# A change to a kernel

A Trainium2 kernel in raw Bass. Each change is traced through the code before it is run; then its result is given, and at the end why.

## The inputs

The reference program's inputs, by name, type and shape:

~~~text
L0_attn_x: float32 [8, 512, 128]
L0_attn_fw_Win: float32 [128, 512]
L0_attn_fw_convw: float32 [256, 4]
L0_attn_fw_convb: float32 [256]
L0_attn_fw_Wx: float32 [256, 40]
L0_attn_fw_Wdt: float32 [8, 256]
L0_attn_fw_bdt: float32 [256]
L0_attn_fw_Alog: float32 [256, 16]
L0_attn_fw_D: float32 [256]
L0_attn_fw_Wout: float32 [256, 128]
L0_attn_bw_Win: float32 [128, 512]
L0_attn_bw_convw: float32 [256, 4]
L0_attn_bw_convb: float32 [256]
L0_attn_bw_Wx: float32 [256, 40]
L0_attn_bw_Wdt: float32 [8, 256]
L0_attn_bw_bdt: float32 [256]
L0_attn_bw_Alog: float32 [256, 16]
L0_attn_bw_D: float32 [256]
L0_attn_bw_Wout: float32 [256, 128]
L0_attn_fwn_w: float32 [128]
L0_attn_fwn_b: float32 [128]
L0_attn_fin_w: float32 [128]
L0_attn_fin_b: float32 [128]
L0_attn_ff_W1: float32 [128, 256]
L0_attn_ff_b1: float32 [256]
L0_attn_ff_W2: float32 [256, 128]
L0_attn_ff_b2: float32 [128]
L0_ffn_w1_w: float32 [512, 128]
L0_ffn_w1_s: float32 [512]
L0_ffn_w2_w: float32 [512, 128]
L0_ffn_w2_s: float32 [512]
L0_ffn_h1_w: float32 [512, 512]
L0_ffn_h1_s: float32 [512]
L0_ffn_h2_w: float32 [512, 512]
L0_ffn_h2_s: float32 [512]
L0_ffn_w3_w: float32 [128, 512]
L0_ffn_w3_s: float32 [128]
L1_attn_wq: float32 [128, 1024]
L1_attn_wk_down: float32 [128, 64]
L1_attn_wv_down: float32 [128, 64]
L1_attn_wk_up: float32 [32, 128]
L1_attn_wv_up: float32 [32, 128]
L1_attn_wo: float32 [1024, 128]
L1_ffn_w_gate: float32 [128, 8]
L1_ffn_w1: float32 [8, 128, 256]
L1_ffn_w3: float32 [8, 128, 256]
L1_ffn_w2: float32 [8, 256, 128]
~~~

## The kernel

This version passes the check below. Parts that the changes do not touch are left out, as marked.

~~~python
import itertools
from contextlib import ExitStack
import numpy as np
import concourse.bass as bass
from concourse import mybir
F32 = mybir.dt.float32
BF16 = mybir.dt.bfloat16
U32 = mybir.dt.uint32
ALU = mybir.AluOpType
ACT = mybir.ActivationFunctionType
AX = mybir.AxisListType
P = 128
T = 512
TT = T // P
D = 128
DI = 256
NH = DI // P
S = 16
R = 8
CU = P // S
NJ = 32 // CU
KC = 4
NU = NH * 16
HID = 512
NC = HID // P
HEADS, KV, LAT = 8, 2, 32
REP = HEADS // KV
E, EH = 8, 256
EPS = 1e-5
SMALL = 0.008
MASKED = -3.0e38
C_ID, C_CEN, C_MEAN, C_RED, C_MASK, C_LT, C_PICK, C_END = 0, 128, 256, 384, 512, 640, 704, 708
# ... lines 33 to 44 left out
    return c
PER = dict(
    x_in=16, kept=16 * 4, stored=16, **{f"ring{i}": 16 * 8 for i in range(8)},
    full_h=12, full_d=3, full=0, y_red=16, att=10,
    xT=1, xkeep=1, z=4, u=4, xd=2, cut=32, brep=32, crep=32, brow=2, absd=4, rpos=4, expd=4, third=4,
    logd=4, series=4, dt=4, du=4, bset=2,
    dA=64, dbu=64, scan=64, hc=64, yskip=4, gated=4, resid=2, sq=6, rstd=6, norm=6,
    s=1, relu=2, a1=4, h0=4, g1=4, g2=4,
    qT=2, kT=4, kz=1, vlat=1, smax=16, split=2, mT=1, pexp=10, rz=2, yT=2,
    x3=1, lg=1, gmax=1, gexp=1, gates=1, ea=16, eh=16, eo=8, acc=8, mv=1, trs=1, outn=1,
    logv=7, lnz=2, dve_m=12, dve_r=15,
)
UNITS = 2 * NU
RING = 8
REDUCE_LAG = 7
AHEAD = 3
WRAP_SCAN, WRAP_REDUCE, WRAP_GATE = 0, 2, 3
DT_SLOT = {1: (4, 5), 2: (22, 23), 3: (38, 39)}
GATE_SLOT = {21: 0, 37: 1, 53: 2}
TILES = ((0, 3), (1, 2))
MAXIMA = 2 * REP * 2
def maximum(i):
    return i // (2 * REP), i // 2 % REP, i % 2
def rounds():
    units = [[(t, j) for t in tiles for j in range(t + 1)] for tiles in TILES]
    return [(k, pair) for k in range(KV) for pair in zip(*units)]
ROUNDS = rounds()
LAST = len(ROUNDS) // KV
def expert_steps():
    for pair in range(0, E + 2, 2):
        yield from (("gate", e) for e in (pair, pair + 1) if e < E)
        yield from (("down", e - 2) for e in (pair, pair + 1) if e >= 2)
        yield from (("up", e) for e in (pair, pair + 1) if e < E)
HEAD = [["xT"], ["xi00", "xi01"], ["z00", "z01"], ["x0"], ["dtp0"], [], ["xi10", "xi11"], ["z10", "z11"], ["x1"]]
HEAD_INDEX = {name: i for i, name in enumerate(itertools.chain(*HEAD))}
HEAD_PIECES = {"zero": HEAD[:6], "one": HEAD[6:], "keep": [[]]}
def freed_head(name):
    half = 2 * int(name[-2]) + int(name[-1]) + 1 if name[0] in "xz" and len(name) > 2 else 0
    if name == "xT":
        return "xT", 1
    if name[:2] == "xi":
        return "u", half
    if name == "dtp0":
        return "rpos", 1
    return ("z", half) if name[0] == "z" else ("xd", int(name[1]) + 1)
def rest_uses():
    uses = [[("mo0", "norm", 1), ("mo1", "norm", 2)], [("var0", "rstd", 1), ("var1", "rstd", 2)],
            [("ff0", "relu", 1), ("ff1", "relu", 2)], [("mo2", "norm", 3)], [("var2", "rstd", 3)],
            [("mo3", "norm", 4)], [("var3", "rstd", 4)]]
    for c in range(0, NC, 2):
        uses += [[(f"a{c}", "a1", c + 1), (f"a{c + 1}", "a1", c + 2)], [(f"b{c}", "h0", c + 1), (f"b{c + 1}", "h0", c + 2)]]
    uses += [[(f"g1_{c}", "g1", c + 1)] for c in range(NC)]
    uses += [[(f"g2_{c}", "g2", c + 1)] for c in range(NC)]
    uses += [[("fo", "resid", 1)], [("var4", "rstd", 5)]]
    uses += [[("q0", "qT", 1), ("q1", "qT", 2)], [("k", "kT", 4), ("v", "vlat", 1)]]
    uses += [[(f"s{i}", "smax", i + 1)] for i in range(MAXIMA)] + [[("mT", "mT", 1)]]
    for i in range(len(ROUNDS) + 1):
        uses += [[(f"e{i}", "pexp", i + 1)] if i < len(ROUNDS) else []]
        if i % LAST == 1:
            uses[-1] += [(f"att{i // LAST}", "yT", i // LAST + 1)]
    uses += [[("ao", "resid", 2)], [("var5", "rstd", 6)]]
    uses += [[("x3", "x3", 1), ("lg", "lg", 1)]]
    for step, e in expert_steps():
        if step == "gate":
            uses += [[(f"ea{e}{c}", "ea", 2 * e + c + 1) for c in range(2)]]
        elif step == "up":
            uses += [[(f"eb{e}{c}", "eh", 2 * e + c + 1) for c in range(2)]]
        else:
            uses += [[(f"eo{e}", "eo", e + 1)]]
    return uses + [[], []]
REST = rest_uses()
REST_INDEX = {name: i for i, name in enumerate(name for step in REST for name, _, _ in step if name[:3] != "att")}
PER["full"] = len(REST_INDEX)
STEP = {name: k for k, step in enumerate(REST) for name, _, _ in step}
HOOKS = {0: ("one",), 1: ("one",), 2: ("one",), 6: ("keep",), STEP["fo"]: ("zero",), STEP["ao"]: ("zero",),
         STEP["var5"]: ("zero",), STEP["x3"]: ("zero",), STEP["x3"] + 1: ("zero",), STEP["x3"] + 2: ("zero",)}
FINAL_HOOKS = {k: names for k, names in HOOKS.items() if names != ("zero",)}
FIRST_HOOKS = {0: ("one",), 1: ("one",), 2: ("one",), 3: ("keep",), 17: ("zero",), 18: ("zero",), 19: ("zero",), 20: ("zero",),
               21: ("zero",), 22: ("zero",)}
EARLY = dict(mo0="g0", mo1="g1", xi10="g2", xi11="g3", var0="g2", var1="g3", z10="g2", z11="g3", ff0="g0", ff1="g1",
             x1="g2", mo2="g3", var2="g0", mo3="g1", var3="g2")
def section(hooks, zero, rest=True):
    pieces = {name: iter(HEAD_PIECES[name]) for name in HEAD_PIECES}
    turn = itertools.cycle(("g2", "g3"))
    uses = []
    for k, step in enumerate(REST if rest else [[]] * (max(hooks) + 1)):
        if rest and k in (STEP["a0"], STEP["ao"]):
            turn = itertools.cycle(("g3", "g0", "g1", "g2") if k == STEP["a0"] else ("g0", "g1", "g2", "g3"))
        names = [(name, semaphore, count, -1) for name, semaphore, count in step] if rest else []
        for hook in hooks.get(k, ()):
            names += [(name, *freed_head(name), zero if hook == "zero" else 0) for name in next(pieces[hook])]
        for name, *freed in names:
            if name[:3] == "att":
                banks = "g2", "g3"
            elif name[0] == "s":
                banks = ("g0", "g1") if int(name[1:]) % 2 == 0 else ("g2", "g3")
            elif name[0] == "e" and name[1:].isdigit():
                banks = "g0", "g1"
            elif name == "mT":
                banks = ("g0",)
            else:
                banks = (EARLY[name] if rest and name in EARLY else next(turn),)
            uses.append((name, banks, tuple(freed)))
    return uses
def place(uses, before):
    placed, last = {}, dict(before)
    for name, banks, freed in uses:
        waits = list(dict.fromkeys(last[bank] for bank in banks if last[bank]))
        placed[name] = banks, waits, REST_INDEX[name] if name in REST_INDEX else HEAD_INDEX.get(name)
        last.update({bank: freed for bank in banks})
    return placed, last
def later(last):
    return {bank: freed and (freed[0], freed[1] if freed[2] > -1 else PER[freed[0]], freed[2] - 1) for bank, freed in last.items()}
NONE = {f"g{i}": None for i in range(4)}
PROLOGUE, _after = place(section({k: ("zero",) for k in range(6)}, 0, False), NONE)
FIRST, _after = place(section(FIRST_HOOKS, 1, False), _after)
FIRST_LAST = [freed for freed in _after.values() if freed]
_, _after = place(section(HOOKS, 1), NONE)
BODY, _after = place(section(HOOKS, 1), later(_after))
FINAL, _after = place(section(FINAL_HOOKS, 1), later(_after))
FLUSH, _ = place(section({}, 1), later(_after))
WEIGHT = dict(mo0=5.3, var0=2.0, ff0=1.8, mo2=2.6, var2=1.0, mo3=1.8, var3=1.0, a0=2.0, b0=2.0, a2=2.0, b2=2.0, fo=3.6, var4=1.0,
              q0=3.1, k=1.6, mT=0.8, ao=1.8, var5=1.0, x3=1.5)
PIECE = dict(xT=0.9, xi00=7.2, z00=1.9, x0=1.7, dtp0=0.9, xi10=7.2, z10=1.9, x1=1.7)
def weight(k):
    name = REST[k][0][0] if REST[k] else "end"
    if name in WEIGHT:
        return WEIGHT[name]
    if name[:2] in ("g1", "g2"):
        return 3.6
    if name[0] == "s":
        return 1.6
    if name[0] == "e" and name[1:].isdigit():
        return 4.4
    return dict(ea=2.0, eb=2.0, eo=1.9, en=1.0)[name[:2]]
def follow():
    pieces = {name: iter(HEAD_PIECES[name]) for name in HEAD_PIECES}
    cost = [weight(k) + sum(PIECE[piece[0]] for hook in HOOKS.get(k, ()) for piece in [next(pieces[hook])] if piece)
            for k in range(len(REST))]
    steps, k, done = [0] * (WRAP_GATE), 0, 0.0
    each = sum(cost) / (UNITS - WRAP_GATE)
    for n in range(UNITS - WRAP_GATE):
        steps.append(0)
        while k < len(cost) and (done + cost[k] / 2 <= each * (n + 1) or n == UNITS - WRAP_GATE - 1):
            done += cost[k]
            k += 1
            steps[-1] += 1
    return steps
FOLLOW = follow()
TURN_EXTRA = 7
TURN_STEPS = [0] * 6 + [1, 0] * 23 + [0] * (UNITS - 52)
def idle():
    while True:
        yield
def side_by_side(units, rest, steps_of_slot, hooks, pieces):
    k = 0
    for steps in steps_of_slot:
        next(units)
        for _ in range(steps):
            next(rest)
            for name in hooks.get(k, ()):
                next(pieces[name])
            k += 1
def alone(steps):
    for _ in steps:
        pass
def two_layer_kernel(nc, a, out):
    B = a["x"].shape[0]
    with ExitStack() as ctx:
        def sb(name, shape, dt=F32):
            return ctx.enter_context(nc.sbuf_tensor("sb_" + name, shape, dt))
        def psum(name):
            return ctx.enter_context(nc.psum_tensor("ps_" + name, [P, T], F32))
        ps_pair = [ctx.enter_context(nc.psum_tensor(f"ps_pair{i}", [P, 2, T], F32)) for i in range(2)]
        bank = {name: psum(name) for name in ("in0", "in1", "brow", "y")}
        ps_in, ps_brow, ps_y = [bank["in0"], bank["in1"]], bank["brow"], bank["y"]
# ... lines 221 to 223 left out
        cut = nc.dram_tensor("cut_dram", [2, 2 * S, T], F32).ap()
        spread = nc.dram_tensor("spread_dram", [2 * NH, P, 2 * T], F32).ap()
# ... lines 226 to 235 left out
        one = sb("one", [P, 1])
# ... lines 237 to 240 left out
        cols = [sb(f"cols{d}", [P, 3, NH]) for d in range(2)]
        wx = [sb(f"wx{d}", [P, NH, R + 2 * S]) for d in range(2)]
        wdt = sb("wdt", [64 + R, DI])
        A = [sb(f"A{d}", [P, NU]) for d in range(2)]
# ... lines 245 to 271 left out
        xT = xpad[:, KC - 1:KC - 1 + T]
# ... lines 273 to 275 left out
        xd = sb("xd", [64 + R + 2 * S, T])
# ... lines 277 to 279 left out
        tlog = sb("tlog", [P, T])
# ... lines 281 to 307 left out
        x3 = yy[:].rearrange("p (n d) -> p n d", n=TT)
# ... lines 309 to 341 left out
        sem = {n: ctx.enter_context(nc.semaphore(n)) for n in PER}
        w_in = ctx.enter_context(nc.semaphore("w_in"))
        w_later = ctx.enter_context(nc.semaphore("w_later"))
        w_tp = ctx.enter_context(nc.semaphore("w_tp"))
        w_cp = ctx.enter_context(nc.semaphore("w_cp"))
        w_set = ctx.enter_context(nc.semaphore("w_set"))
        w_fold = ctx.enter_context(nc.semaphore("w_fold"))
        w_exp = ctx.enter_context(nc.semaphore("w_exp"))
        w_sum = ctx.enter_context(nc.semaphore("w_sum"))
        block = ctx.enter_context(nc.Block())
        turn_banks = [bank[f"g{i}"] for i in range(2)]
        def first(name):
            return 16 if name in ("x_in", "kept", "stored", "cut", "brep", "crep") or name.startswith("ring") else 1
        def counts(b, base=0):
            def at(ahead):
                def row(name, k):
                    if isinstance(b, int):
                        return max((b + base + ahead) * PER[name] + k + first(name), first(name))
                    more = (base + ahead) * PER[name] + k + first(name)
                    assert more > 0, (name, k, ahead)
                    return b * PER[name] + more
                return row
            return at
        def out_rows(b):
            return out[bass.ds(b, 1)].rearrange("o (n p) d -> p (o n) d", p=P)
        def turned():
            yield from (("alog", d) for d in range(2))
            yield from (("w1", 0), ("w2", 0))
            yield from (("h1", c) for c in range(NC))
            yield from (("h2", c) for c in range(NC))
            yield from (("bias", 0), ("w3", 0), ("wq", 0), ("wq", 1), ("wup", 0), ("wqk", 0), ("wvo", 0), ("wvo", 1))
        TURNED = list(turned())
        TURN = {x: i for i, x in enumerate(TURNED)}
        M_LOADS, R_LOADS = 19, 37
        @block.sync
        def _(sp):
# ... lines 378 to 421 left out
            def sequence(at, nxt, x_next=None):
                def count(row, name, k):
                    value = row(name, k)
                    if not isinstance(value, int):
                        sp.compute_val(value)
                    return value
                def keep(row, hf):
                    sp.wait_ge(sem["du"], row("du", hf + 1))
                    sp.dma_start(spread[hf], dd[:].rearrange("p a t -> p (a t)")).then_inc(sem["kept"], 16)
                def load(row, n):
                    hf, j, q = n // 16, n % 16 // 4, n % 4
                    kept, freed = count(row, "kept", 16 * (hf + 1)), count(row, "scan", n - RING + 1)
                    if n % 16 == 0:
                        sp.wait_ge(sem["kept"], kept)
                    sp.wait_ge(sem["scan"], freed)
                    rows = spread[hf, 32 * q + CU * j:32 * q + CU * (j + 1), :]
                    sp.dma_start(ring[:, n % RING, :, :].rearrange("p a t -> p (a t)"),
                                 rows.unsqueeze(0).broadcast_to([S, CU, 2 * T])
                                 ).then_inc(sem[f"ring{n % RING}"], 16)
                def keep_cut(row, d):
                    made, b_out, c_out = count(row, "xd", d + 1), count(row, "brep", 16 * d), count(row, "crep", 16 * d)
                    sp.wait_ge(sem["xd"], made)
                    sp.wait_ge(sem["brep"], b_out)
                    sp.wait_ge(sem["crep"], c_out)
                    sp.dma_start(cut[d], xd[64 * d + R:64 * d + R + 2 * S, :]).then_inc(sem["cut"], 16)
                def load_cut(row, d):
                    there, b_free, c_free = count(row, "cut", 16 * (d + 1)), count(row, "brow", d), count(row, "hc", NU * d - NU)
                    sp.wait_ge(sem["cut"], there)
                    sp.wait_ge(sem["brow"], b_free)
                    sp.dma_start(brep[:], cut[d, 0:S, :].unsqueeze(1).broadcast_to([S, CU, T])).then_inc(sem["brep"], 16)
                    sp.wait_ge(sem["hc"], c_free)
                    sp.dma_start(crep[d][:], cut[d, S:2 * S, :].unsqueeze(1).broadcast_to([S, CU, T])).then_inc(sem["crep"], 16)
                if x_next is None and nxt:
                    keep_cut(at(0), 0)
                    keep(at(0), 0)
                    load_cut(at(0), 0)
                    return
                for n in range(UNITS):
                    if n % 16 == 14 and n + 2 < UNITS:
                        keep(at(0), (n + 2) // 16)
                    load(at(0), n)
                    if n == 2 and nxt:
                        sp.wait_ge(sem["full_h"], at(0)("full_h", HEAD_INDEX["xT"] + 1))
                        sp.dma_start(xtok[:], x_next.rearrange("o (n p) d -> p (o n) d", p=P)).then_inc(sem["x_in"], 16)
                    elif n == 18:
                        keep_cut(at(0), 1)
                    elif n == 22:
                        load_cut(at(0), 1)
                if nxt:
                    keep_cut(at(1), 0)
                    keep(at(1), 0)
                    load_cut(at(1), 0)
            sequence(counts(0), True)
            sequence(counts(0), True, a["x"][1:2])
            with sp.Fori(0, B - 2) as b:
# ... lines 477 to 479 left out
        def _(pe):
# ... lines 481 to 528 left out
            pe.wait_ge(w_in, 16 * M_LOADS)
            def claim_of(at, tab):
                def claim(name):
                    for semaphore, count, ahead in tab[name][1]:
                        pe.wait_ge(sem[semaphore], at(ahead)(semaphore, count))
                    return bank[tab[name][0][0]]
                return claim
            def dt_product(row, hf):
                d, h = divmod(hf, NH)
                pe.wait_ge(sem["xd"], row("xd", d + 1))
                pe.wait_ge(sem["gated"], row("gated", hf - 1))
                rows = slice(64 * d, 64 * d + R)
                pe.matmul(ps_y[:], wdt[rows, h * P:(h + 1) * P], xd[rows, :], start=True, stop=True
                          ).then_inc(sem["full_d"], 1)
            def reduce(row, k):
                hf, j = divmod(k, 4)
                if j == 0 and hf < 3:
                    pe.wait_ge(sem["rpos"], row("rpos", hf + 2))
                elif j == 0:
                    pe.wait_ge(sem["gated"], row("gated", hf))
                pe.wait_ge(sem["hc"], row("hc", 4 * k + 4))
                for q in range(4):
                    red = const[:, C_RED + 32 * j:C_RED + 32 * j + 32]
                    ins = pe.matmul(ps_y[32 * q:32 * q + 32, :], red, hc[:, (4 * k + q) % 6, :],
                                    start=(j == 0), stop=(j == 3))
                ins.then_inc(sem["y_red"], 1)
            def units(at, prev, nxt):
                for n in range(UNITS):
                    if n == WRAP_REDUCE and prev:
                        reduce(at(-1), UNITS // 4 - 1)
                    for hf, slots in DT_SLOT.items():
                        if n == slots[0]:
                            dt_product(at(0), hf)
                    if n >= REDUCE_LAG and (n - REDUCE_LAG) % 4 == 0:
                        reduce(at(0), (n - REDUCE_LAG) // 4)
                    yield
            def head(at, ahead, d, tab):
                row, claim = at(ahead), claim_of(at, tab)
                def product(name, lhs, rhs, rows=slice(0, P)):
                    o = claim(name)
                    for i, (l, r) in enumerate(zip(lhs, rhs)):
                        ins = pe.matmul(o[rows, :], l, r, start=(i == 0), stop=(i == len(lhs) - 1))
                    ins.then_inc(sem["full_h"], 1)
                def shifted(k):
                    return xpad[:, k:k + T] if d == 0 else xpad[:, T + 2 * (KC - 1) - 1 - k:KC - 2 - k if k < KC - 1 else None:-1][:, 0:T]
                if d == 0:
                    pe.wait_ge(sem["x_in"], row("x_in", 16))
                    o = claim("xT")
                    for n in range(TT):
                        ins = pe.transpose(o[:, n * P:(n + 1) * P], xtok[:, n, :], ident)
                    ins.then_inc(sem["full_h"], 1)
                    yield
                pe.wait_ge(sem["xT"], row("xT", 1))
                for h in range(NH):
                    product(f"xi{d}{h}", [winx[d][:, k, h * P:(h + 1) * P] for k in range(KC)],
                            [shifted(k) for k in range(KC)])
                yield
                for h in range(NH):
                    product(f"z{d}{h}", [winz[d][:, h * P:(h + 1) * P]], [shifted(KC - 1)])
                yield
                pe.wait_ge(sem["u"], row("u", 2 * d + 2))
                product(f"x{d}", [wx[d][:, h, :] for h in range(NH)], [u[d][:, h, :] for h in range(NH)],
                        slice(64 * d, 64 * d + R + 2 * S))
                yield
                if d == 0:
                    pe.wait_ge(sem["xd"], row("xd", 1))
                    product("dtp0", [wdt[0:R, 0:P]], [xd[0:R, :]])
                    yield
                    yield
            def rest(at, tab):
                row, claim = at(-1), claim_of(at, tab)
                def done(ins):
                    ins.then_inc(sem["full"], 1)
                def product(name, lhs, rhs):
                    o = claim(name)
                    for i, (l, r) in enumerate(zip(lhs, rhs)):
                        ins = pe.matmul(o[:], l, r, start=(i == 0), stop=(i == len(lhs) - 1))
                    done(ins)
                pe.wait_ge(sem["xkeep"], row("xkeep", 1))
                pe.wait_ge(sem["gated"], row("gated", 4))
                for d in range(2):
                    product(f"mo{d}", [center] + [wout[d][:, h, :] for h in range(NH)],
                            [xkept[:]] + [gT[d][:, h, :] for h in range(NH)])
                yield
                def variance(n, squares):
                    pe.wait_ge(sem["sq"], row("sq", n + 1))
                    product(f"var{n}", [mean], [squares])
# ... lines 616 to 652 left out
                def group(k, hf):
                    return slice(LAT * (2 * k + hf), LAT * (2 * k + hf + 1))
# ... lines 655 to 700 left out
                def values(i):
                    k, units = ROUNDS[i]
                    if i % LAST == 0:
                        claim(f"att{k}")
                        pe.wait_ge(sem["vlat"], row("vlat", 1))
                    pe.wait_ge(sem["pexp"], row("pexp", i + 1))
                    for hf, (t, j) in enumerate(units):
                        for into, w in ((ps_att, vlat[:, j, k * LAT:(k + 1) * LAT]), (ps_z, ones[:])):
                            for r in range(REP):
                                ins = pe.matmul(into[LAT * r:LAT * (r + 1), t * P:(t + 1) * P], w,
                                                pexp[i % 3][:, hf, r * P:(r + 1) * P],
                                                start=(i % LAST == 0 and hf == 0), stop=(i % LAST == LAST - 1 and hf == 1))
                    ins.then_inc(sem["att"], 1)
# ... lines 714 to 746 left out
                def down(e):
                    o = claim(f"eo{e}")
                    pe.wait_ge(sem["eh"], row("eh", 2 * e + 2))
                    for n in range(TT):
                        for c in range(2):
                            ins = pe.matmul(o[:, n * D:(n + 1) * D], eh[:, e % 2, c, n * P:(n + 1) * P],
                                            ew2[:, e, c, :], start=(c == 0), stop=(c == 1))
                    done(ins)
# ... lines 755 to 784 left out
        def _(act):
            EXP_LN, SILU, GELU = "natural_log_exp_and_others", "silu_and_others", "gelu_and_others"
            loaded = [None]
            def table(name):
                if loaded[0] != name:
                    act.preload_act_table_set(name)
                    loaded[0] = name
# ... lines 792 to 798 left out
            def dt_step(row, hf, made):
                d, h = divmod(hf, NH)
                table(EXP_LN)
                act.wait_ge(sem["dt"], row("dt", hf))
                act.activation(tlog[:], made[:], ACT.Abs, bias=cols[d][:, 1, h:h + 1]
                               ).then_inc(sem["absd"], 1)
                act.wait_ge(sem["absd"], row("absd", hf + 1))
                act.activation(texp[:], tlog[:], ACT.Exp, scale=-1.0).then_inc(sem["expd"], 1)
                act.wait_ge(sem["expd"], row("expd", hf + 1))
                act.wait_ge(sem["kept"], row("kept", 16 * hf))
                act.activation(tser, texp[:], ACT.Identity, scale=1.0 / 3.0, bias=mhalf[:, 0:1]
                               ).then_inc(sem["third"], 1)
                act.activation(tlog[:], texp[:], ACT.Ln, bias=one[:, 0:1]).then_inc(sem["logd"], 1)
            def decay(row, n):
                table(EXP_LN)
                d, m = divmod(n, NU)
                half, j, q = m // 16, m % 16 // 4, m % 4
                g = (4 * half + q) * NJ + j
                act.wait_ge(sem[f"ring{n % RING}"], row(f"ring{n % RING}", 16 * (n // RING + 1)))
                act.activation(ring[:, n % RING, 0, :], ring[:, n % RING, 0, :], ACT.Exp,
                               scale=A[d][:, g:g + 1]).then_inc(sem["dA"], 1)
            def units(at, prev, nxt):
                for n in range(UNITS):
                    for hf, slots in DT_SLOT.items():
                        if n == slots[0]:
                            act.wait_ge(sem["full_d"], at(0)("full_d", hf))
                            dt_step(at(0), hf, ps_y)
                    for m in range(max(2 * n - 1, 0), 2 * n + 1) if n <= AHEAD else (n + AHEAD,):
                        if m < UNITS:
                            decay(at(0), m)
                    yield
            def head(at, ahead, d, tab, prev=True):
                row = at(ahead)
                def full(name):
                    act.wait_ge(sem["full_h"], row("full_h", tab[name][2] + 1))
                    return bank[tab[name][0][0]]
                if d == 0:
                    act.wait_ge(sem["full_h"], row("full_h", HEAD_INDEX["z11"] + 1 - PER["full_h"]))
                    act.activation(xT, full("xT")[:], ACT.Copy).then_inc(sem["xT"], 1)
                    yield
                table(SILU)
                if d == 0:
                    act.wait_ge(sem["gated"], row("gated", 2 - PER["gated"]))
                elif prev:
                    act.wait_ge(sem["full"], at(-1)("full", REST_INDEX["mo1"] + 1))
                for h in range(NH):
                    act.activation(u[d][:, h, :], full(f"xi{d}{h}")[:], ACT.Silu, bias=cols[d][:, 0, h:h + 1]
                                   ).then_inc(sem["u"], 1)
                yield
                table(SILU)
                act.wait_ge(sem["gated"], row("gated", 2 * d - 2))
                for h in range(NH):
                    act.activation(sz[d][:, h, :], full(f"z{d}{h}")[:], ACT.Silu).then_inc(sem["z"], 1)
                yield
                yield
                if d == 0:
                    dt_step(row, 0, full("dtp0"))
                    yield
                    yield
            def keep_x(at, prev):
                if prev:
                    act.wait_ge(sem["full"], at(-1)("full", REST_INDEX["mo3"] + 1))
                act.activation(xkept[:], xT, ACT.Copy).then_inc(sem["xkeep"], 1)
                yield
            def rest(at, tab, out_row):
                row = at(-1)
                def full(name):
                    act.wait_ge(sem["full"], row("full", tab[name][2] + 1))
                    return bank[tab[name][0][0]]
                def square(n, bias):
                    act.activation(sq[:], full(f"mo{n}")[:], ACT.Square, bias=bias).then_inc(sem["sq"], 1)
                def root(n):
                    table(EXP_LN)
                    act.wait_ge(sem["norm"], row("norm", n))
                    act.activation(rstd[:], full(f"var{n}")[:], ACT.Ln, bias=eps[:, 0:1]).then_inc(sem["logv"], 1)
                    table(EXP_LN)
                    act.wait_ge(sem["logv"], row("logv", n + 1))
                    act.activation(rstd[:], rstd[:], ACT.Exp, scale=-0.5).then_inc(sem["rstd"], 1)
# ... lines 877 to 936 left out
                        act.wait_ge(sem["full"], row("full", REST_INDEX[f"e{i}"] + 1))
                        if i >= 3:
                            act.wait_ge(sem["att"], row("att", i - 2))
# ... lines 940 to 943 left out
                        act.wait_ge(sem["att"], row("att", i))
# ... lines 945 to 954 left out
                act.activation(x3.rearrange("p n d -> p (n d)"), full("x3")[:], ACT.Copy).then_inc(sem["x3"], 1)
# ... lines 956 to 996 left out
        def _(dve):
# ... lines 998 to 1012 left out
                def link(ins):
                    links[0] += 1
                    ins.then_inc(w_fold, 1)
                    dve.wait_ge(w_fold, links[0])
# ... lines 1017 to 1058 left out
                    yield
                for _ in range(TURN_EXTRA):
                    yield
            def dt_step(row, hf, k, made=ps_y):
                d, h = divmod(hf, NH)
                def link(i, ins):
                    ins.then_inc(sem["dve_m"], 1)
                    dve.wait_ge(sem["dve_m"], row("dve_m", 3 * hf + i))
                if k == 0:
                    dve.wait_ge(sem["absd"], row("absd", hf + 1))
                    dve.tensor_scalar(tpos[:], made[:], cols[d][:, 1, h:h + 1], 0.0,
                                      ALU.add, ALU.max).then_inc(sem["rpos"], 1)
                elif k == 1:
                    dve.wait_ge(sem["series"], row("series", hf + 1))
                    link(1, dve.scalar_tensor_tensor(dd[:, 0, :], tser, 1.0, texp[:], ALU.add, ALU.mult))
                    dve.wait_ge(sem["logd"], row("logd", hf + 1))
                    link(2, dve.tensor_scalar(tsel, texp[:], SMALL, None, ALU.is_gt))
                    dve.memset(tick[:], 0.0)
                    link(3, dve.copy_predicated(dd[:, 0, :], tsel, tlog[:]))
                    dve.tensor_tensor(dd[:, 0, :], dd[:, 0, :], tpos[:], ALU.add).then_inc(sem["dt"], 1)
                    dve.wait_ge(sem["dt"], row("dt", hf + 1))
                    dve.tensor_tensor(dd[:, 1, :], dd[:, 0, :], u[d][:, h, :], ALU.mult
                                      ).then_inc(sem["du"], 1)
            def drive(row, n):
                if n % NU == 0:
                    dve.wait_ge(sem["brep"], row("brep", 16 * (n // NU + 1)))
                    dve.wait_ge(sem["dbu"], row("dbu", n))
                    dve.tensor_copy(ps_brow[:], brep[:]).then_inc(sem["brow"], 1)
                    dve.wait_ge(sem["brow"], row("brow", n // NU + 1))
                dve.wait_ge(sem["scan"], row("scan", n - 1))
                dve.wait_ge(sem[f"ring{n % RING}"], row(f"ring{n % RING}", 16 * (n // RING + 1)))
                dve.tensor_tensor(ps_in[n % 2][:], ring[:, n % RING, 1, :], ps_brow[:], ALU.mult
                                  ).then_inc(sem["dbu"], 1)
            def scan(row, n):
                dve.wait_ge(sem["dbu"], row("dbu", n + 1))
                dve.wait_ge(sem["dA"], row("dA", n + 1))
                dve.wait_ge(sem["hc"], row("hc", n - 3))
                dve.tensor_tensor_scan(hst[:, n % 4, :], ring[:, n % RING, 0, :], ps_in[n % 2][:], 0.0,
                                       ALU.mult, ALU.add).then_inc(sem["scan"], 1)
            def gate(at, ahead, hf, prev):
                row = at(ahead)
                d, h = divmod(hf, NH)
                dve.wait_ge(sem["y_red"], row("y_red", 4 * hf + 4))
                dve.scalar_tensor_tensor(ps_y[:], u[d][:, h, :], cols[d][:, 2, h:h + 1], ps_y[:],
                                         ALU.mult, ALU.add).then_inc(sem["yskip"], 1)
                dve.wait_ge(sem["yskip"], row("yskip", hf + 1))
                if d == 0 and prev:
                    dve.wait_ge(sem["full"], at(ahead - 1)("full", REST_INDEX["mo0"] + 1))
                o = gT[d][:, h, :] if d == 0 else gT[d][:, h, ::-1]
                dve.tensor_tensor(o, ps_y[:], sz[d][:, h, :], ALU.mult).then_inc(sem["gated"], 1)
            def units(at, prev, nxt):
                for n in range(UNITS):
                    for hf, slots in DT_SLOT.items():
                        if n in slots:
                            dt_step(at(0), hf, slots.index(n))
                    drive(at(0), n)
                    if n >= 1:
                        scan(at(0), n - 1)
                    elif prev:
                        scan(at(-1), UNITS - 1)
                    if n in GATE_SLOT:
                        gate(at, 0, GATE_SLOT[n], prev)
                    elif n == WRAP_GATE and prev:
                        gate(at, -1, 3, prev)
                    yield
            def head(at, ahead, d, tab):
                row = at(ahead)
                for _ in range(3 if d == 0 else 2):
                    yield
                rows = slice(64 * d, 64 * d + R + 2 * S)
                dve.wait_ge(sem["cut"], row("cut", 16 * d - 16))
                dve.wait_ge(sem["full_h"], row("full_h", tab[f"x{d}"][2] + 1))
                dve.tensor_copy(xd[rows, :], bank[tab[f"x{d}"][0][0]][rows, :]).then_inc(sem["xd"], 1)
                yield
                if d == 0:
                    for k in range(2):
                        dt_step(row, 0, k, bank[tab["dtp0"][0][0]])
                        yield
            def rest(at, tab):
                row = at(-1)
                def use(name):
                    return bank[tab[name][0][0]]
                def full(name):
                    dve.wait_ge(sem["full"], row("full", tab[name][2] + 1))
                    return use(name)
                links = [0]
                def link(ins):
                    links[0] += 1
                    ins.then_inc(sem["dve_r"], 1)
                    dve.wait_ge(sem["dve_r"], row("dve_r", links[0]))
                def scaled(n, dst):
                    dve.wait_ge(sem["rstd"], row("rstd", n + 1))
                    if n in (2, 3):
                        ins = dve.scalar_tensor_tensor(dst, use(f"mo{n}")[:], cb[:, n - 2:n - 1], rstd[:], ALU.add, ALU.mult)
                    else:
                        ins = dve.tensor_tensor(dst, use(f"mo{n}")[:] if n < 2 else res[:], (res if n == 1 else rstd)[:], ALU.mult)
                    return ins.then_inc(sem["norm"], 1)
# ... lines 1156 to 1178 left out
                dve.tensor_tensor(res[:], full("fo")[:], xn[:, 0, :], ALU.add).then_inc(sem["resid"], 1)
# ... lines 1180 to 1189 left out
                def split(tl):
                    m = nmax[:, tl, :, :, :].rearrange("p r k h -> p r (k h)")
                    hi, mid, lo = (nsplit[:, tl, :, :, part] for part in range(3))
                    dve.wait_ge(sem["smax"], row("smax", (tl + 1) * MAXIMA // 2))
                    link(dve.tensor_copy(hi, m))
                    link(dve.tensor_tensor(m, m, hi, ALU.subtract))
                    link(dve.tensor_copy(mid, m))
                    dve.tensor_tensor(lo, m, mid, ALU.subtract).then_inc(sem["split"], 1)
# ... lines 1198 to 1200 left out
                    dve.wait_ge(sem["full"], row("full", REST_INDEX[f"s{i}"] + 1))
# ... lines 1202 to 1214 left out
                dve.tensor_tensor(res[:], full("ao")[:], xn[:, 1, :], ALU.add).then_inc(sem["resid"], 1)
# ... lines 1216 to 1231 left out
                def more_gates():
                    link(dve.tensor_tensor(cgt, cgt, ceq, ALU.add))
                    link(dve.tensor_reduce(rank[:], cgt, AX.X, ALU.add))
                    dve.wait_ge(sem["gexp"], row("gexp", 1))
                    link(dve.scalar_tensor_tensor(gsel[:], rank[:], 2.0, lexp[:], ALU.is_lt, ALU.mult))
                    link(dve.tensor_reduce(gsum[:], gsel[:], AX.X, ALU.add))
                    link(dve.reciprocal(gsum[:], gsum[:]))
                    dve.tensor_tensor(gates[:], gsel[:], gsum[:].unsqueeze(2).broadcast_to([P, TT, E]), ALU.mult
                                      ).then_inc(sem["gates"], 1)
# ... lines 1241 to 1245 left out
                            dve.wait_ge(sem["full"], row("full", REST_INDEX[f"eo{e - 2}"] + 1))
# ... lines 1247 to 1294 left out
        def _(pool):
# ... lines 1296 to 1298 left out
            pool.memset(xpad[:], 0.0).then_inc(w_set, 1)
            def dt_step(row, hf):
                pool.wait_ge(sem["third"], row("third", hf + 1))
                pool.tensor_tensor(tser, tser, texp[:], ALU.mult).then_inc(sem["series"], 1)
            def read_out(row, n):
                if n % NU == 0:
                    pool.wait_ge(sem["crep"], row("crep", 16 * (n // NU + 1)))
                pool.wait_ge(sem["scan"], row("scan", n + 1))
                pool.wait_ge(sem["y_red"], row("y_red", (n - 6) // 4 + 1 if n >= 6 else 0))
                pool.tensor_tensor(hc[:, n % 6, :], hst[:, n % 4, :], crep[n // NU][:], ALU.mult
                                   ).then_inc(sem["hc"], 1)
            def head(at, ahead):
                for _ in range(4):
                    yield
                dt_step(at(ahead), 0)
                yield
                yield
            def units(at, prev, nxt):
                for n in range(UNITS):
                    for hf, slots in DT_SLOT.items():
                        if n == slots[0]:
                            dt_step(at(0), hf)
                    if n >= 1:
                        read_out(at(0), n - 1)
                    elif prev:
                        read_out(at(-1), UNITS - 1)
                    yield
            def rest(at):
                row = at(-1)
                for _ in range(21):
                    yield
                pool.wait_ge(sem["full"], row("full", REST_INDEX["fo"] + 1))
                pool.tensor_tensor(nought[:], nought[:], nought[:], ALU.mult)
                pool.memset(kz[:], 0.0).then_inc(sem["kz"], 1)
                for _ in range(2 + MAXIMA + 1 + len(ROUNDS) + 1):
                    yield
                for _ in range(3):
                    yield
                for step, e in expert_steps():
                    if step == "down":
                        if e == 0:
                            pool.wait_ge(sem["x3"], row("x3", 1))
                        else:
                            pool.wait_ge(sem["acc"], row("acc", e))
                        pool.wait_ge(sem["eo"], row("eo", e + 1))
                        pool.tensor_tensor(acc, gy[:, e % 2, :, :], x3 if e == 0 else acc, ALU.add
                                           ).then_inc(sem["acc"], 1)
                    yield
                yield
                yield
            at = counts(0)
            alone(head(at, 0))
            side_by_side(units(at, False, True), idle(), TURN_STEPS, FIRST_HOOKS, dict(one=idle(), zero=head(at, 1), keep=idle()))
            with pool.Fori(0, B - 2) as b:
                at = counts(b, 1)
                side_by_side(units(at, True, True), rest(at), FOLLOW, HOOKS, dict(one=idle(), zero=head(at, 1), keep=idle()))
            at = counts(B - 1)
            side_by_side(units(at, True, False), rest(at), FOLLOW, {}, {})
            at = counts(B)
            read_out(at(-1), UNITS - 1)
            alone(rest(at))
_PRE = {"L0_attn_": "", "L0_ffn_": "", "L1_attn_": "", "L1_ffn_": ""}
def _short(name):
    for pre in _PRE:
        if name.startswith(pre):
            short = name[len(pre):]
            return "e" + short if pre == "L1_ffn_" and short in ("w1", "w2", "w3") else short
    return name
def kernel(**inputs):
# ... lines 1368 to 1373 left out
    for name, value in list(inputs.items()) + [("const", constants())]:
# ... lines 1375 to 1377 left out
        args[_short(name)] = nc.dram_tensor(key, v.shape, _mybir.dt.from_np(v.dtype), kind="ExternalInput").ap()
    shape = inputs["L0_attn_x"].shape
    out = nc.dram_tensor("out_dram", shape, F32, kind="ExternalOutput").ap()
# ... lines 1381 to 1384 left out
~~~

## The check

Each version is built for the chip and then run in the instruction-level simulator with its race detector on. The run must end, and the outputs must be finite and agree with the reference within bounds. A version can fail by a data race, a semaphore race, a deadlock, NaN or inf, wrong values, a read of memory that it has not written, or a refusal by the build. The simulator fills memory that was never written with NaN and refuses most reads of bytes that still belong to an earlier tile.

## Change 1, to the kernel above

~~~diff
--- before.py
+++ after.py
@@ -45,7 +45,7 @@
     return c
 PER = dict(
     x_in=16, kept=16 * 4, stored=16, **{f"ring{i}": 16 * 8 for i in range(8)},
-    full_h=12, full_d=3, full=0, y_red=16, att=10,
+    full_h=15, full=0, y_red=16, att=10,
     xT=1, xkeep=1, z=4, u=4, xd=2, cut=32, brep=32, crep=32, brow=2, absd=4, rpos=4, expd=4, third=4,
     logd=4, series=4, dt=4, du=4, bset=2,
     dA=64, dbu=64, scan=64, hc=64, yskip=4, gated=4, resid=2, sq=6, rstd=6, norm=6,
@@ -58,8 +58,8 @@
 RING = 8
 REDUCE_LAG = 7
 AHEAD = 3
+KEEP_AT = {16: 2, 24: 3}
 WRAP_SCAN, WRAP_REDUCE, WRAP_GATE = 0, 2, 3
-DT_SLOT = {1: (4, 5), 2: (22, 23), 3: (38, 39)}
 GATE_SLOT = {21: 0, 37: 1, 53: 2}
 TILES = ((0, 3), (1, 2))
 MAXIMA = 2 * REP * 2
@@ -75,17 +75,18 @@
         yield from (("gate", e) for e in (pair, pair + 1) if e < E)
         yield from (("down", e - 2) for e in (pair, pair + 1) if e >= 2)
         yield from (("up", e) for e in (pair, pair + 1) if e < E)
-HEAD = [["xT"], ["xi00", "xi01"], ["z00", "z01"], ["x0"], ["dtp0"], [], ["xi10", "xi11"], ["z10", "z11"], ["x1"]]
+HEAD = [["xT"], ["xi00", "xi01"], ["z00", "z01"], ["x0"], ["dtp0"], [], ["dtp1"], [],
+        ["xi10", "xi11"], ["z10", "z11"], ["x1"], ["dtp2"], [], ["dtp3"], []]
 HEAD_INDEX = {name: i for i, name in enumerate(itertools.chain(*HEAD))}
-HEAD_PIECES = {"zero": HEAD[:6], "one": HEAD[6:], "keep": [[]]}
+HEAD_PIECES = {"zero": HEAD[:8], "one": HEAD[8:], "keep": [[]]}
 def freed_head(name):
     half = 2 * int(name[-2]) + int(name[-1]) + 1 if name[0] in "xz" and len(name) > 2 else 0
     if name == "xT":
         return "xT", 1
     if name[:2] == "xi":
         return "u", half
-    if name == "dtp0":
-        return "rpos", 1
+    if name[:3] == "dtp":
+        return "rpos", int(name[3]) + 1
     return ("z", half) if name[0] == "z" else ("xd", int(name[1]) + 1)
 def rest_uses():
     uses = [[("mo0", "norm", 1), ("mo1", "norm", 2)], [("var0", "rstd", 1), ("var1", "rstd", 2)],
@@ -116,11 +117,11 @@
 REST_INDEX = {name: i for i, name in enumerate(name for step in REST for name, _, _ in step if name[:3] != "att")}
 PER["full"] = len(REST_INDEX)
 STEP = {name: k for k, step in enumerate(REST) for name, _, _ in step}
-HOOKS = {0: ("one",), 1: ("one",), 2: ("one",), 6: ("keep",), STEP["fo"]: ("zero",), STEP["ao"]: ("zero",),
-         STEP["var5"]: ("zero",), STEP["x3"]: ("zero",), STEP["x3"] + 1: ("zero",), STEP["x3"] + 2: ("zero",)}
+HOOKS = {0: ("one",), 1: ("one",), 2: ("one",), STEP["a0"]: ("one",), STEP["b0"]: ("one",), STEP["g1_1"]: ("one",),
+         STEP["g1_2"]: ("one",), 6: ("keep",), STEP["fo"]: ("zero",), STEP["ao"]: ("zero",),
+         STEP["var5"]: ("zero",), STEP["x3"]: ("zero",), **{STEP["x3"] + i: ("zero",) for i in (1, 2, 14, 15)}}
 FINAL_HOOKS = {k: names for k, names in HOOKS.items() if names != ("zero",)}
-FIRST_HOOKS = {0: ("one",), 1: ("one",), 2: ("one",), 3: ("keep",), 17: ("zero",), 18: ("zero",), 19: ("zero",), 20: ("zero",),
-               21: ("zero",), 22: ("zero",)}
+FIRST_HOOKS = {**{k: ("one",) for k in (0, 1, 2, 4, 5, 7, 8)}, 3: ("keep",), **{k: ("zero",) for k in range(17, 25)}}
 EARLY = dict(mo0="g0", mo1="g1", xi10="g2", xi11="g3", var0="g2", var1="g3", z10="g2", z11="g3", ff0="g0", ff1="g1",
              x1="g2", mo2="g3", var2="g0", mo3="g1", var3="g2")
 def section(hooks, zero, rest=True):
@@ -156,7 +157,7 @@
 def later(last):
     return {bank: freed and (freed[0], freed[1] if freed[2] > -1 else PER[freed[0]], freed[2] - 1) for bank, freed in last.items()}
 NONE = {f"g{i}": None for i in range(4)}
-PROLOGUE, _after = place(section({k: ("zero",) for k in range(6)}, 0, False), NONE)
+PROLOGUE, _after = place(section({k: ("zero",) for k in range(8)}, 0, False), NONE)
 FIRST, _after = place(section(FIRST_HOOKS, 1, False), _after)
 FIRST_LAST = [freed for freed in _after.values() if freed]
 _, _after = place(section(HOOKS, 1), NONE)
@@ -165,7 +166,7 @@
 FLUSH, _ = place(section({}, 1), later(_after))
 WEIGHT = dict(mo0=5.3, var0=2.0, ff0=1.8, mo2=2.6, var2=1.0, mo3=1.8, var3=1.0, a0=2.0, b0=2.0, a2=2.0, b2=2.0, fo=3.6, var4=1.0,
               q0=3.1, k=1.6, mT=0.8, ao=1.8, var5=1.0, x3=1.5)
-PIECE = dict(xT=0.9, xi00=7.2, z00=1.9, x0=1.7, dtp0=0.9, xi10=7.2, z10=1.9, x1=1.7)
+PIECE = dict(xT=0.9, xi00=7.2, z00=1.9, x0=1.7, dtp0=0.9, dtp1=0.9, dtp2=0.9, dtp3=0.9, xi10=7.2, z10=1.9, x1=1.7)
 def weight(k):
     name = REST[k][0][0] if REST[k] else "end"
     if name in WEIGHT:
@@ -191,8 +192,8 @@
             steps[-1] += 1
     return steps
 FOLLOW = follow()
-TURN_EXTRA = 7
-TURN_STEPS = [0] * 6 + [1, 0] * 23 + [0] * (UNITS - 52)
+TURN_EXTRA = 9
+TURN_STEPS = [0] * 5 + [1] * 9 + [0] + [1, 0] * 14 + [0] * 17 + [1, 0, 1, 0]
 def idle():
     while True:
         yield
@@ -455,10 +456,15 @@
                     keep_cut(at(0), 0)
                     keep(at(0), 0)
                     load_cut(at(0), 0)
+                    keep(at(0), 1)
                     return
                 for n in range(UNITS):
-                    if n % 16 == 14 and n + 2 < UNITS:
-                        keep(at(0), (n + 2) // 16)
+                    if n in KEEP_AT:
+                        keep(at(0), KEEP_AT[n])
+                    if n == 60 and nxt:
+                        keep_cut(at(1), 0)
+                        keep(at(1), 0)
+                        load_cut(at(1), 0)
                     load(at(0), n)
                     if n == 2 and nxt:
                         sp.wait_ge(sem["full_h"], at(0)("full_h", HEAD_INDEX["xT"] + 1))
@@ -468,9 +474,7 @@
                     elif n == 22:
                         load_cut(at(0), 1)
                 if nxt:
-                    keep_cut(at(1), 0)
-                    keep(at(1), 0)
-                    load_cut(at(1), 0)
+                    keep(at(1), 1)
             sequence(counts(0), True)
             sequence(counts(0), True, a["x"][1:2])
             with sp.Fori(0, B - 2) as b:
@@ -533,18 +537,9 @@
                         pe.wait_ge(sem[semaphore], at(ahead)(semaphore, count))
                     return bank[tab[name][0][0]]
                 return claim
-            def dt_product(row, hf):
-                d, h = divmod(hf, NH)
-                pe.wait_ge(sem["xd"], row("xd", d + 1))
-                pe.wait_ge(sem["gated"], row("gated", hf - 1))
-                rows = slice(64 * d, 64 * d + R)
-                pe.matmul(ps_y[:], wdt[rows, h * P:(h + 1) * P], xd[rows, :], start=True, stop=True
-                          ).then_inc(sem["full_d"], 1)
             def reduce(row, k):
                 hf, j = divmod(k, 4)
-                if j == 0 and hf < 3:
-                    pe.wait_ge(sem["rpos"], row("rpos", hf + 2))
-                elif j == 0:
+                if j == 0:
                     pe.wait_ge(sem["gated"], row("gated", hf))
                 pe.wait_ge(sem["hc"], row("hc", 4 * k + 4))
                 for q in range(4):
@@ -556,9 +551,6 @@
                 for n in range(UNITS):
                     if n == WRAP_REDUCE and prev:
                         reduce(at(-1), UNITS // 4 - 1)
-                    for hf, slots in DT_SLOT.items():
-                        if n == slots[0]:
-                            dt_product(at(0), hf)
                     if n >= REDUCE_LAG and (n - REDUCE_LAG) % 4 == 0:
                         reduce(at(0), (n - REDUCE_LAG) // 4)
                     yield
@@ -590,9 +582,10 @@
                 product(f"x{d}", [wx[d][:, h, :] for h in range(NH)], [u[d][:, h, :] for h in range(NH)],
                         slice(64 * d, 64 * d + R + 2 * S))
                 yield
-                if d == 0:
-                    pe.wait_ge(sem["xd"], row("xd", 1))
-                    product("dtp0", [wdt[0:R, 0:P]], [xd[0:R, :]])
+                rows = slice(64 * d, 64 * d + R)
+                for h in range(NH):
+                    pe.wait_ge(sem["xd"], row("xd", d + 1))
+                    product(f"dtp{NH * d + h}", [wdt[rows, h * P:(h + 1) * P]], [xd[rows, :]])
                     yield
                     yield
             def rest(at, tab):
@@ -800,7 +793,7 @@
                 d, h = divmod(hf, NH)
                 table(EXP_LN)
                 act.wait_ge(sem["dt"], row("dt", hf))
-                act.activation(tlog[:], made[:], ACT.Abs, bias=cols[d][:, 1, h:h + 1]
+                act.activation(tlog[:], made()[:], ACT.Abs, bias=cols[d][:, 1, h:h + 1]
                                ).then_inc(sem["absd"], 1)
                 act.wait_ge(sem["absd"], row("absd", hf + 1))
                 act.activation(texp[:], tlog[:], ACT.Exp, scale=-1.0).then_inc(sem["expd"], 1)
@@ -819,10 +812,6 @@
                                scale=A[d][:, g:g + 1]).then_inc(sem["dA"], 1)
             def units(at, prev, nxt):
                 for n in range(UNITS):
-                    for hf, slots in DT_SLOT.items():
-                        if n == slots[0]:
-                            act.wait_ge(sem["full_d"], at(0)("full_d", hf))
-                            dt_step(at(0), hf, ps_y)
                     for m in range(max(2 * n - 1, 0), 2 * n + 1) if n <= AHEAD else (n + AHEAD,):
                         if m < UNITS:
                             decay(at(0), m)
@@ -851,8 +840,8 @@
                     act.activation(sz[d][:, h, :], full(f"z{d}{h}")[:], ACT.Silu).then_inc(sem["z"], 1)
                 yield
                 yield
-                if d == 0:
-                    dt_step(row, 0, full("dtp0"))
+                for hf in range(NH * d, NH * d + NH):
+                    dt_step(row, hf, lambda: full(f"dtp{hf}"))
                     yield
                     yield
             def keep_x(at, prev):
@@ -1059,7 +1048,7 @@
                     yield
                 for _ in range(TURN_EXTRA):
                     yield
-            def dt_step(row, hf, k, made=ps_y):
+            def dt_step(row, hf, k, made):
                 d, h = divmod(hf, NH)
                 def link(i, ins):
                     ins.then_inc(sem["dve_m"], 1)
@@ -1108,9 +1097,6 @@
                 dve.tensor_tensor(o, ps_y[:], sz[d][:, h, :], ALU.mult).then_inc(sem["gated"], 1)
             def units(at, prev, nxt):
                 for n in range(UNITS):
-                    for hf, slots in DT_SLOT.items():
-                        if n in slots:
-                            dt_step(at(0), hf, slots.index(n))
                     drive(at(0), n)
                     if n >= 1:
                         scan(at(0), n - 1)
@@ -1130,9 +1116,9 @@
                 dve.wait_ge(sem["full_h"], row("full_h", tab[f"x{d}"][2] + 1))
                 dve.tensor_copy(xd[rows, :], bank[tab[f"x{d}"][0][0]][rows, :]).then_inc(sem["xd"], 1)
                 yield
-                if d == 0:
+                for hf in range(NH * d, NH * d + NH):
                     for k in range(2):
-                        dt_step(row, 0, k, bank[tab["dtp0"][0][0]])
+                        dt_step(row, hf, k, bank[tab[f"dtp{hf}"][0][0]])
                         yield
             def rest(at, tab):
                 row = at(-1)
@@ -1307,17 +1293,15 @@
                 pool.wait_ge(sem["y_red"], row("y_red", (n - 6) // 4 + 1 if n >= 6 else 0))
                 pool.tensor_tensor(hc[:, n % 6, :], hst[:, n % 4, :], crep[n // NU][:], ALU.mult
                                    ).then_inc(sem["hc"], 1)
-            def head(at, ahead):
-                for _ in range(4):
-                    yield
-                dt_step(at(ahead), 0)
-                yield
-                yield
+            def head(at, ahead, d):
+                for _ in range(4 if d == 0 else 3):
+                    yield
+                for hf in range(NH * d, NH * d + NH):
+                    dt_step(at(ahead), hf)
+                    yield
+                    yield
             def units(at, prev, nxt):
                 for n in range(UNITS):
-                    for hf, slots in DT_SLOT.items():
-                        if n == slots[0]:
-                            dt_step(at(0), hf)
                     if n >= 1:
                         read_out(at(0), n - 1)
                     elif prev:
@@ -1347,13 +1331,13 @@
                 yield
                 yield
             at = counts(0)
-            alone(head(at, 0))
-            side_by_side(units(at, False, True), idle(), TURN_STEPS, FIRST_HOOKS, dict(one=idle(), zero=head(at, 1), keep=idle()))
+            alone(head(at, 0, 0))
+            side_by_side(units(at, False, True), idle(), TURN_STEPS, FIRST_HOOKS, dict(one=head(at, 0, 1), zero=head(at, 1, 0), keep=idle()))
             with pool.Fori(0, B - 2) as b:
                 at = counts(b, 1)
-                side_by_side(units(at, True, True), rest(at), FOLLOW, HOOKS, dict(one=idle(), zero=head(at, 1), keep=idle()))
+                side_by_side(units(at, True, True), rest(at), FOLLOW, HOOKS, dict(one=head(at, 0, 1), zero=head(at, 1, 0), keep=idle()))
             at = counts(B - 1)
-            side_by_side(units(at, True, False), rest(at), FOLLOW, {}, {})
+            side_by_side(units(at, True, False), rest(at), FOLLOW, FINAL_HOOKS, dict(one=head(at, 0, 1), keep=idle()))
             at = counts(B)
             read_out(at(-1), UNITS - 1)
             alone(rest(at))
~~~

### Trace

1. Inventory in diff order.
- `PER`: `full_h` goes 12 to 15, `full_d` is removed.
- `KEEP_AT` replaces the modulo rule; `DT_SLOT` is removed.
- `HEAD` gains `dtp1`, `dtp2`, `dtp3` with empty pieces; `freed_head` maps them to `rpos`.
- `HOOKS`, `FIRST_HOOKS`, `PROLOGUE`, `PIECE`, `TURN_EXTRA`, `TURN_STEPS`: new placement on banks g0 to g3 and new slots.
- Sync: the four `keep` calls and the next `keep_cut`/`load_cut` move (`dd`, `spread`, `cut`, `brep`, `crep`).
- PE: `dt_product` into `ps_y` is gone, `reduce` loses its `rpos` wait, and `head` makes all dtp products.
- ACT, DVE, Pool: `dt_step` moves from `units` to `head`; `made` becomes a lambda on ACT.
- Pool passes `head(..., 1)` as "one", and `FINAL_HOOKS` at the end.

2. Counts. The head names are xT 0, xi00 1, xi01 2, z00 3, z01 4, x0 5, dtp0 6, dtp1 7, xi10 8, xi11 9, z10 10, z11 11, x1 12, dtp2 13, dtp3 14. That is 15, equal to `full_h=15`. PE increments in this order only if "one" finishes before "zero". In FIRST, "one" is at 0,1,2,4,5,7,8 and "zero" at 17..24. In the body, "one" is at 0,1,2,7,8,12,13 and "zero" at 19,51,52,53,54,55,67,68. The order holds. Key 6 ("keep") does not collide with a0 = 7.

3. Yields. Direction 0 makes 8 on PE (1+1+1+1+4), ACT (4+4), DVE (3+1+4) and Pool (4+4). Direction 1 makes 7 on each. The hooks give 8 and 7, so no generator runs dry or falls behind. `TURN_STEPS` has 5+9+1+28+17+4 = 64 entries and sums to 25. Formerly 23 steps went with 7 extras, now 25 with 9, so `turned` keeps its real steps.

4. Does the lambda catch a wrong `hf`? `made()` is called inside `dt_step(row, hf, ...)` before the loop advances, so it takes the current name.

5. `ps_y`. The `rpos` and `full_d` waits that went protected only the dt product in that bank. `reduce` with j == 0 now waits `row("gated", hf)`, so the preceding gate has read `ps_y` before the restart. For hf = 0 this means all four gates of the previous row. DVE waits `y_red` before its read. Closed.

6. Turned-over banks. A dtp bank is freed by `rpos`, incremented by DVE's `tensor_scalar`, which waits `absd`, which ACT's Abs raises after its own read of the bank. Both readers are covered. DVE has no `full_h` wait there, but `absd` follows ACT's wait. `section` lists rest names and then hooks within a step, matching `side_by_side`.

7. `dd` and scratch. ACT waits `dt` at hf before writing `tlog`, and `kept` at 16*hf before `tser`. DVE writes `dd[:, 0, :]` only after `series`, which follows `third`, hence that `kept`. So `dd` is not overwritten while its DMA reads. Each `keep` waits a `du` that itself needed the previous `kept`, so two `kept` DMAs never share the semaphore in flight. The Trainium skill warns of exactly that sharing for DMA counts.

8. Does moving `keep` to n = 60 hit `spread[0]` still being read? load(59) waited for 52 scans, so loads 0 to 51 have landed; `spread[0]` is read only by 0..15. `spread[1]` is rewritten after load 63, its readers being 16..31. `spread[2]` and `spread[3]` at 16 and 24 were last read in the previous row. `brep` is replaced after both `brow`, and `crep[0]` after 32 `hc`. The old `cut[0]` is read before both `brep` and `crep` are full, which `keep_cut` waits for. Closed.

9. `xd`, `u`. DVE overwrites `xd` rows 0..71 for the next row only after PE's x0 product, which follows dtp1 on PE; MATMULs complete in program order. `u[0]` is rewritten after two gates, DVE's `du` reads being earlier still. `u[1]` waits for mo1 of the previous row. ACT's xT write waits for z11: 12-15 on the next row, the right count.

10. Deadlock in FIRST. Steps 0..8 sit at slots 5..13. dtp2 is at slot 9 and its `du` at 10; dtp3 at slot 12 waits `kept` 48. Sync reaches keep(2) after load 15, which needs 8 scans, reached by DVE at slot 8. ACT's decay(16) comes at slot 13. Free. Zero pieces: k = 21, 22 at slots 39, 41; dtp1 at 60, 62. Sync's n = 60 needs `du` of hf 0, done at 41; decay(60) is at ACT slot 57. Free.

11. Deadlock in the body. The costs sum to 212.6, so each slot gets 212.6/61 = 3.485. By midpoints: step 7 falls in slot 10, 8 in 11, 12 in 14, 13 in 15. keep(2) needs `du` from slot 11, while ACT first needs load 16 at slot 13. keep(3) needs slot 15, and load 24 is needed at ACT slot 21. Step 54 falls in slot 49 and 55 in 50, ahead of ACT slot 57 where decay(60) needs the n = 60 group. Step 67 falls in slot 57, after decay(60), so keep(0) has been issued and its `kept` arrives. Step 68 is slot 58, and keep(1) follows load 63. No cycle.

12. Does the extra bank at step 67 close a cycle? Order: eo2 b, eo3 b+1, dtp1 b+2, eb40 b+3, eb41 b. The claim of eb41 waits for eo2's reader; formerly eb50 did. DVE reads `eo{e-2}` in a partly hidden loop (1241-1245, 1247 on). If it read eo2 only after eb41, PE and DVE would block. The printed lines do not show the order, so nothing is found here. Near a0, dtp2 takes g1 and a3 takes it next, freed by DVE in step 7; that one is closed.

13. Final section. Pool now passes `FINAL_HOOKS` with "one", giving seven calls, and sync with `nxt` false issues keep 2 and 3 only, as hf 0 and 1 were kept one row earlier. Prologue: keep(1) follows keep(0), which ACT's hf 1 waits for. Aliases of `texp`, `tser`, `tpos` lie in unseen lines; they were already used beneath other rest work.

14. Weighing: all traced counts, orders and slots agree. The riskiest new access is DVE's overwrite of the single `dd` for hf 1 to 3 ahead of time, closed by `act.wait_ge(sem["kept"], row("kept", 16 * hf))`. The remaining risk is a bank cycle at step 67. The forecast is a pass.

Verdict before the run: it passes the check (chance of passing: 80 in 100).

### Result

The version passed the check.

## Why change 1 passed

A near version deadlocked:

~~~text
DeadlockException: Deadlock detected!
simulate(): machine quiescent with 24 timeline(s) still parked — deadlock:
  Core 0: DVE waits for an instruction of its own.
  The program has branches, so an instruction said to be still to come may never run.
  Core 0: DVE is stuck at I-5514 (TensorCopy, kernel.py:1075): dbu (Sem134) is 64 and must be >= 65. DVE I-5528 (TensorTensor, kernel.py:1079) would add 1, but comes 4 instructions after this wait, on the same engine; 127 more instructions would add to it.
  Core 0: ACT is stuck at I-3646 (Activation, kernel.py:811): ring6 (Sem109) is 144 and must be >= 160. SP I-406 (DMACopy, kernel.py:439) would add 16, but SP is stuck at it; 15 mo
~~~

From that version to this one:

~~~diff
--- before.py
+++ after.py
@@ -194,5 +194,5 @@
 FOLLOW = follow()
 TURN_EXTRA = 9
-TURN_STEPS = [0] * 5 + [1] * 9 + [0] + [1, 0] * 14 + [0] * 16 + [1, 0, 1, 0]
+TURN_STEPS = [0] * 5 + [1] * 9 + [0] + [1, 0] * 14 + [0] * 17 + [1, 0, 1, 0]
 def idle():
     while True:
~~~

The easiest place to break was the hand-written slot table. `side_by_side` calls `next(units)` once per entry of `steps_of_slot`, so `TURN_STEPS` must have `UNITS` = 64 entries. The passing line gives 5 + 9 + 1 + 28 + 17 + 4 = 64 and sums to 25 steps (9 + 14 + 2), covering `FIRST_HOOKS` up to k = 24.

The near version has 16 zeros, so 63 entries with the same sum. Every hook still runs, but unit slot 63 of the first row is never generated. That drops `drive(63)` and `scan(62)` on DVE, `read_out(62)` on Pool and `reduce` 14 on PE.

The message fits to the unit. `dbu` counts from 1, so 63 drives leave 64. In the loop's first trip `row("dbu", 0)` = 64 + 0 + 1 = 65, and the missing increment now comes only after the wait on the same engine: "DVE waits for an instruction of its own". `scan` would stand at 63 (computed, not printed); the next row's `load` of n = 6 needs 64, which agrees with `ring6` staying at 16 + 8·16 = 144 below 160.

The deciding rule comes from the code: one slot entry per unit. The moved dt steps also hold, since `kept`, `rpos` and `gated` still order `dd`, the banks and `ps_y`.

On a chip. No chip run of this version is shown, and a pass in the simulator leaves that open.

The trace in hindsight. The forecast was right. Step 3 decided it: 64 entries, sum 25, and 8 and 7 yields on PE, ACT, DVE and Pool all recount. Steps 10 and 11 also recount, 212.6/61 = 3.485 included.

A false step, 9: "xd rows 0..71". Direction 0 writes `rows = slice(64 * d, 64 * d + R + 2 * S)`, which is rows 0..39. Its conclusion stands.

Step 12 left the eo2/eb41 bank order open on left-out lines, and step 13 the aliases of `texp`, `tser` and `tpos`. The pass settles both for the simulator.

To carry over. When a change rewrites a hand-written slot list that also drives a generator, check its length against the unit count as well as its sum against the steps. One missing entry drops the last unit's increments, and the next row then waits for them for ever.
